# A change to a kernel

A Trainium2 kernel in raw Bass. Each change is traced through the code before it is run; then its result is given, and at the end why.

## The inputs

From the reference program:

~~~python
kernel_name = 'mk_flamingo_gated_d2_seqx_r8_ba0e2f'
~~~

The reference program's inputs, by name, type and shape:

~~~text
x: float32 [8, 56, 128]
ctx_1024: float32 [8, 1500, 128]
g_xattn: float32 [2]
g_ffn: float32 [2]
L0_ffn_w_q: float32 [128, 1024]
L0_ffn_keys: float32 [8, 32, 2, 64]
L0_ffn_w_down: float32 [8192, 128]
L0_ffn_w_up: float32 [8192, 128]
L1_xattn_Wq: float32 [128, 128]
L1_xattn_bq: float32 [128]
L1_xattn_Wk: float32 [128, 128]
L1_xattn_bk: float32 [128]
L1_xattn_Wv: float32 [128, 128]
L1_xattn_bv: float32 [128]
L1_xattn_Wo: float32 [128, 128]
L1_xattn_bo: float32 [128]
L1_ffn_W_router: float32 [128, 8]
L1_ffn_b_router: float32 [8]
L1_ffn_W1: float32 [8, 128, 512]
L1_ffn_b1: float32 [8, 512]
L1_ffn_W2: float32 [8, 512, 128]
L1_ffn_b2: float32 [8, 128]
~~~

## The kernel

This version passes the check below. Parts that the changes do not touch are left out, as marked.

~~~python
from contextlib import ExitStack
import concourse.bass as bass
from concourse import mybir
ALU = mybir.AluOpType
ACT = mybir.ActivationFunctionType
AX_X = mybir.AxisListType.X
F32 = mybir.dt.float32
BF16 = mybir.dt.bfloat16
F16 = mybir.dt.float16
I32 = mybir.dt.int32
U32 = mybir.dt.uint32
P = 128
BIG = 1.0e20
EPS = 1.0e-5
def view(ap, dims, offset=0):
    return bass.AP(tensor=ap.tensor, offset=ap.offset + offset, ap=[list(ap.ap[0])] + dims)
def build_gated_layers(nc, x_T, ctx_T, ctx_nat, g_xattn, g_ffn, weights, fold_w, w_tab, W1, W2, out):
    NB, NJ, D = out.shape
    NI = ctx_T.shape[1] // NB
    TOK = NB * NJ
    LB = P // NB
    C = 100
    NS = NI // C
    assert NS * C == NI and NS < LB and D == P
    BS = LB * (NJ + NS - 2)
    assert NI <= 2048
    STEPS = NJ + NS - 1
    PADJ = NS - 1
    JW = NJ + PADJ
    SLOT = C + 1
    OFF = float(NS * SLOT + 1)
    NEVER = 4096.0
    assert 2 * LB * SLOT - OFF <= 2048
    PIECE = 500
    NPIECE = NI // PIECE
    SPP = PIECE // C
    PAIRS = NB // 2
    UN = NPIECE * PAIRS
    J64 = P // 2
    SQ_RING, D_RING = 3, 3
    TB = 5
    NTB = STEPS // TB
    assert NTB * TB == STEPS
    KRING = 4
    STORES = 8
    VALUE_BANKS = (0, 1, 4, 5, 6, 7)
    EARLY_VALUES = 16
    DT_STEPS = PIECE // C
    NHK, NK = 8, 32
    FOLD = fold_w.shape[1] // 3 * 2
    NH = 16
    DH = D // NH
    HQ = NH * NJ
    NCH = -(-NI // P)
    VT, VTW = NH // 2, 2 * DH + 1
    VW = VT * VTW
    UNITS = NH // 2 * NPIECE
    PRODUCTS = ((0, 0), (1, 0), (2, 0), (0, 2), (0, 1), (1, 1))
    NPR = len(PRODUCTS) * 2 * DH
    KPIECE = 375
    KPB = NI // KPIECE
    NKP = NB * KPB
    KBANKS = (4, 5, 6, 7)
    KEYS_OF_CHUNK = [0, 1] + 7 * [3] + 5 * [2]
    KEY_STEPS = [range(sum(KEYS_OF_CHUNK[:k]), sum(KEYS_OF_CHUNK[:k + 1])) for k in range(NTB)]
    assert KPIECE * KPB == NI and KRING == len(KBANKS) and NKP == sum(KEYS_OF_CHUNK)
    MAXROW_AT = 10
    LEAD = 4
    DUE = [min(3 * (g + 1), 2 * (g + 1) + LEAD, (NB - 1) * UNITS) for g in range(NB * NCH)]
    assert all(DUE[b * NCH + MAXROW_AT - 1] >= (b + 1) * UNITS for b in range(NB - 1))
    NE, F = W1.shape[0], W1.shape[2]
    FC = F // P
    TT = TOK // 4
    CUT = 3 * TT
    LN_COLS = ((0, TOK),) + 3 * ((0, CUT), (CUT, TOK))
    LN_BANK = (0, 0, 7, 0, 3, 0, 3)
    PAIR_COLS = ((0, 2 * NJ), (2 * NJ, TOK))
    CODES = [(k * TB, TB) for k in range(NTB - 1)] + [(STEPS - TB, TB - 1), (STEPS - 1, 1)]
    NCODES = len(CODES)
    TILES = (range(3), range(3, 4))
    assert CUT % NJ == 0
    with ExitStack() as ctx:
        def sb(name, shape, dt=F32):
            return ctx.enter_context(nc.sbuf_tensor(name, shape, dt))
        def sem(name):
            return ctx.enter_context(nc.semaphore(name))
        banks = ctx.enter_context(nc.psum_tensor("banks", [P, 8, 512], F32))
        ps = [banks[:, i, :] for i in range(8)]
        ctxT = sb("ctxT", [P, NB * NI])
        N_DIST, N_NAT, N_JUMP, N_R = NB * BS + P, 4 * NS * D, NJ * C, (STEPS + 1) * SLOT
# ... lines 91 to 95 left out
        N_B = TB * C
        NVALS = NCH * NB * VW + 32
# ... lines 98 to 100 left out
        KQW = -(-3 * KPIECE // 2)
# ... lines 102 to 106 left out
        NW = NS * D
# ... lines 108 to 114 left out
        R = arena[:, o_R:]
        mring = work[:, 0:2 * N_B]
        dts = work[:, 2 * N_B:4 * N_B]
# ... lines 118 to 125 left out
        def later(rows, n, dt=F32):
            nonlocal taken
            words = n if dt == F32 else -(-n // 2)
            ap = work[0:rows, taken:taken + words]
            taken += words
            assert taken <= 10 * N_B + TB * SLOT
            return ap if dt == F32 else ap.bitcast(dt)
# ... lines 133 to 141 left out
        ident = sb("ident", [P, P])
        wts = sb("wts", [P, weights.shape[1]])
        at = 0
        def weight(n):
            nonlocal at
            at += n
            return wts[:, at - n:at]
# ... lines 149 to 153 left out
        key_parts = nc.dram_tensor("key_parts", (NB, 3, P, NI), BF16, kind="Internal").ap()
        G = 2 * DH
# ... lines 156 to 170 left out
        ZW = STEPS + 1
        zt = mring[:, 0:NB * ZW].rearrange("p (b j) -> p b j", b=NB)
        hit_at = mring[:, NB * ZW:NB * ZW + 2 * SLOT]
        EB = work[0:C, 6 * N_B:6 * N_B + NB * ZW // 2].bitcast(F16).rearrange("c (b j) -> c b j", b=NB)
        assert NB * ZW + 2 * SLOT <= 2 * N_B and NB * ZW <= 2 * N_B
        EDGES = NJ + 1
# ... lines 177 to 184 left out
        U = work[:, 8 * N_B:8 * N_B + NB // 2 * D].rearrange("p (t d) -> p t d", d=D)
# ... lines 186 to 202 left out
        SUM_BANK = (6, 7, 5, 4)
# ... lines 204 to 219 left out
        KPW = NH // 2 * NI // 2
        kp_words = [ctxT[:, 0:KPW], ctxT[:, KPW:2 * KPW], arena[:, o_kp:o_kp + KPW]]
        KP = [w.bitcast(BF16).rearrange("p (m i) -> p m i", m=NH // 2) for w in kp_words]
        assert o_kp + 4 * NHK * 2 * D <= o_R + N_R and KPW <= 4 * NHK * 2 * D
        QP = arena[:, o_att + 2 * HQ:o_att + 6 * HQ].bitcast(BF16).rearrange(
# ... lines 225 to 227 left out
        QS = later(P, 3 * 2 * TOK, BF16).rearrange("p (x n) -> p x n", x=3)
# ... lines 229 to 233 left out
        both = arena[:, o_att + 6 * HQ:o_att + 6 * HQ + 8 * NJ]
# ... lines 235 to 241 left out
        OAB = QS.rearrange("p x n -> p (x n)").bitcast(F32)[:, 0:2 * TOK].rearrange("p (a n) -> p a n", a=2)
# ... lines 243 to 281 left out
        s_turn = sem("distances_turned")
        s_dot = sem("dots_ready")
        s_d2 = sem("squared_distances_ready")
        s_dist = sem("distances_ready")
        s_dt = sem("distances_by_lane")
        s_dtc = sem("distances_by_lane_copied")
        s_scan = sem("column_scanned")
# ... lines 289 to 376 left out
        def piece(a, u):
            n, g = u // PAIRS, u % PAIRS
            return a.rearrange("p (b i) -> p b i", b=NB)[:, 2 * g:2 * g + 2, n * PIECE:(n + 1) * PIECE]
        def rises_of(k):
            o = N_B - C if k == NCODES - 1 else 0
            return rises[:, o:o + CODES[k][1] * C]
        def left_of(k):
            return left_last[:, :] if k == NCODES - 1 else left[k % 2][:, 0:CODES[k][1] * C]
# ... lines 385 to 392 left out
            def store_keys(n):
                sp.wait_ge(s_kx[2], n + 1)
                i = n % KPB * KPIECE
                sp.dma_start(key_parts[n // KPB, :, :, i:i + KPIECE].rearrange("x p i -> p x i"),
                             kq[n % STORES]).then_inc(s_kd[n % STORES], 16)
# ... lines 398 to 409 left out
            def load_key_parts(b):
                for c, (kx, _) in enumerate(PRODUCTS):
                    if b < 2 and c >= 2:
                        sp.wait_ge(s_kpl[b][c % 2], 16 * (c // 2))
                    sp.dma_start(KP[b % 3][c:NPR:len(PRODUCTS), :, :],
                                 key_parts[b, kx].rearrange("(m r) i -> r m i", r=2 * DH)
                                 ).then_inc(s_kpl[b % 3][c % 2], 16)
# ... lines 417 to 434 left out
        def _(pool):
            n = 0
            def done(ins):
                nonlocal n
                n += 1
                ins.then_inc(s_pool, 1)
            done(nc.gpsimd.memset(ident[:, :], 0.0))
            done(nc.gpsimd.iota(pidx[:, :], [[1, 1]], base=0, channel_multiplier=1))
            done(nc.gpsimd.memset(first[:, :], 0.0))
# ... lines 444 to 446 left out
            done(nc.gpsimd.iota(rowc2[:, :], [[2 * SLOT, NS]], base=2 - int(OFF), channel_multiplier=2,
                                allow_small_or_imprecise_dtypes=True))
            pool.wait_ge(s_pool, n)
            done(nc.gpsimd.affine_select(out=ident[:, :], in_=ident[:, :], compare_op=ALU.not_equal, fill=1.0,
                                         base=0, pattern=[[-1, P]], channel_multiplier=1))
            done(nc.gpsimd.affine_select(out=first[:, :], in_=first[:, :], compare_op=ALU.not_equal, fill=1.0,
                                         base=0, pattern=[[-LB, NB]], channel_multiplier=1))
            bv_ = blk[:, :].rearrange("p (b s) -> p b s", s=LB)
            done(nc.gpsimd.affine_select(out=bv_, in_=bv_, compare_op=ALU.is_ge, fill=0.0,
                                         base=0, pattern=[[-LB, NB], [0, LB]], channel_multiplier=1))
            pool.wait_ge(s_pool, n)
            nc.gpsimd.affine_select(out=bv_, in_=bv_, compare_op=ALU.is_ge, fill=0.0,
                                    base=LB - 1, pattern=[[LB, NB], [0, LB]], channel_multiplier=-1
                                    ).then_inc(s_const, 1)
            s_t = s_tabs
            done2 = lambda ins: ins.then_inc(s_t, 1)
            pool.wait_ge(s_lane32, 1)
            done2(nc.gpsimd.tensor_scalar(mk[:, 0:1], l32[:, :], float(DH), None, ALU.is_lt))
            done2(nc.gpsimd.tensor_scalar(mk2[:, :], l32[:, :], float(2 * DH), None, ALU.is_lt))
            pool.wait_ge(s_t, 2)
            done2(nc.gpsimd.tensor_tensor(mk[:, 1:2], mk2[:, :], mk[:, 0:1], ALU.subtract))
            done2(nc.gpsimd.tensor_scalar(mku[:, :], mk2[:, :], -1.0, 1.0, ALU.mult, ALU.add))
            pool.wait_ge(s_dt, NTB)
            for r in range(STORES):
                pool.wait_ge(s_kd[r], 16 * len(range(r, NKP, STORES)))
            vt = vals[:, 0:NCH * NB * VW].rearrange("p (c g w) -> p c g w", g=VT, w=VTW)
            nc.gpsimd.memset(vt[:, :, :, 2 * DH], 1.0).then_inc(s_vz, 1)
            nc.gpsimd.memset(vals[:, NCH * NB * VW:], 0.0).then_inc(s_vz, 1)
            nc.gpsimd.memset(vt[:, NCH - 1::NCH, 0, 0:32 - VTW], 0.0).then_inc(s_vz, 1)
            pool.wait_ge(s_hit, 1)
            nc.gpsimd.memset(U, 0.0).then_inc(s_laid, 1)
            nc.gpsimd.tensor_copy(rows16x, rowc2[:, :].unsqueeze(2).broadcast_to([C, NS, EDGES])).then_inc(s_laid, 1)
            pool.wait_ge(s_ebc, 2)
            done2(nc.gpsimd.iota(kiota, [[0, 2 * NHK], [1, NK]], base=-NK, channel_multiplier=0,
                                 allow_small_or_imprecise_dtypes=True))
            for t in range(4):
                pool.wait_ge(s_idx, t + 1)
                for h in range(NHK):
                    c = t * NHK + h
                    nc.gpsimd.indirect_dma_start(
                        out=gath[:, t, h, :], out_offset=None, in_=w_tab[:, :],
                        in_offset=bass.IndirectOffsetOnAxis(ap=idx[:, c:c + 1], axis=0)).then_inc(s_gath[t], 16)
            pool.wait_ge(s_t, 5)
            done2(nc.gpsimd.memset(QP[NPR:P, :, :, :], 0.0))
            pool.wait_ge(s_t, 6)
            done2(nc.gpsimd.memset(sel, 0.0))
            done2(nc.gpsimd.memset(identb, 0.0))
            pool.wait_ge(s_t, 8)
            selv = sel.rearrange("p (t m) -> p t m", m=32)
            done2(nc.gpsimd.affine_select(out=selv, in_=selv, compare_op=ALU.not_equal, fill=1.0, base=-2 * DH,
                                          pattern=[[-32, 4], [0, 32]], channel_multiplier=1))
            done2(nc.gpsimd.affine_select(out=identb, in_=identb, compare_op=ALU.not_equal, fill=1.0, base=0,
                                          pattern=[[-1, P]], channel_multiplier=1))
            pool.wait_ge(s_t, 10)
            pool.wait_ge(s_ex, NB // 2)
            nc.gpsimd.memset(ctxT[NPR:P, 0:2 * KPW], 1.0 + 0x3F80 / 2.0 ** 23).then_inc(s_one, 1)
            pool.wait_ge(s_otok, 4)
            pool.wait_ge(s_one, 1)
            nc.gpsimd.memset(kp_words[2][NPR:P, :], 1.0 + 0x3F80 / 2.0 ** 23).then_inc(s_one, 1)
            pool.wait_ge(s_one, 2)
            nc.gpsimd.iota(eiota[:, :, :], [[0, 4], [1, NE]], base=-NE, channel_multiplier=0,
                           allow_small_or_imprecise_dtypes=True).then_inc(s_et, 1)
            nc.gpsimd.memset(sele, 0.0).then_inc(s_et, 1)
            for part in range(3):
                pool.wait_ge(s_et, 2 + part)
                nc.gpsimd.affine_select(out=sele, in_=sele, compare_op=ALU.not_equal, fill=1.0, base=-part * NE,
                                        pattern=[[-1, NE], [0, P]], channel_multiplier=1).then_inc(s_et, 1)
            pool.wait_ge(s_t, 10)
            steps = 0
            def step(ins):
                nonlocal steps
                steps += 1
                ins.then_inc(s_nst, 1)
                pool.wait_ge(s_nst, steps)
            half = lambda i: nd[:, i, :]
            for b in range(NB - 1):
                pool.wait_ge(s_dnc, b + 1)
                step(nc.gpsimd.tensor_tensor(
                    masked[:, :].rearrange("p (x m q) -> p x m q", m=2, q=NJ),
# ... lines 526 to 530 left out
                nc.gpsimd.tensor_tensor(half(1), half(1), mku[:, 0:1].broadcast_to([P, 2 * NJ]), ALU.add
                                        ).then_inc(s_ndm, 1)
                pool.wait_ge(s_rcp, b + 1)
                step(nc.gpsimd.tensor_tensor(half(0), half(0), half(1), ALU.mult))
                nc.gpsimd.tensor_tensor(OAB[:, :, b * NJ:(b + 1) * NJ], half(0).rearrange("p (a q) -> p a q", a=2),
# ... lines 536 to 538 left out
        def _(act):
# ... lines 540 to 543 left out
            def squares(u):
                act.wait_ge(s_ctx[u], 16)
                if u >= SQ_RING:
                    act.wait_ge(s_dot, u - SQ_RING + 1)
                nc.scalar.activation(sqT[:, u % SQ_RING, :, :], piece(ctxT, u), ACT.Square).then_inc(s_sq, 1)
            def dist_of(u):
                n, g = u // PAIRS, u % PAIRS
                act.wait_ge(s_turn, u + 1)
                nc.scalar.activation(view(dist[:, :], [[JW, SPP], [BS, 2], [1, NJ]], 2 * g * BS + n * SPP * JW + PADJ),
                                     view(ps[2 + 4 * (u % 2)][0:C, :], [[P, SPP], [J64, 2], [1, NJ]]), ACT.Sqrt
                                     ).then_inc(s_dist, 1)
            squares(0)
            act.wait_ge(s_mw, 1)
            for i, (lo, hi) in enumerate(PAIR_COLS):
                act.wait_ge(s_var, i + 1)
                nc.scalar.activation(rstd[:, lo:hi], ps[i][:, lo:hi], ACT.Sqrt, bias=epsc[:, 0:1]).then_inc(s_std, 1)
            squares(1)
            squares(2)
            def lane_distances(q):
                act.wait_ge(s_dt, q + 1)
                if q >= 2:
                    act.wait_ge(s_scan, DT_STEPS * (q - 1))
                nc.scalar.activation(dts[:, (q % 2) * PIECE:(q % 2 + 1) * PIECE], ps[q % 2][:, 0:PIECE],
                                     ACT.Copy).then_inc(s_dtc, 1)
            def key_step(n):
                if n < NKP:
                    act.wait_ge(s_kp, n + 1)
                    if n >= STORES:
                        act.wait_ge(s_kd[n % STORES], 16 * (n // STORES))
                    nc.scalar.activation(kq[n % STORES][:, 0, :], ps[KBANKS[n % KRING]][:, 0:KPIECE], ACT.Identity,
                                         bias=cols[:, 1:2]).then_inc(s_kx[0], 1)
                for x in (1, 2):
                    m = n - x
                    if 0 <= m < NKP:
                        act.wait_ge(s_kr[x - 1], m + 1)
                        nc.scalar.activation(kq[m % STORES][:, x, :], ps[KBANKS[m % KRING]][:, 0:KPIECE], ACT.Identity,
                                             bias=cols[:, 1:2]).then_inc(s_kx[x], 1)
            def rise_signs(k):
                act.wait_ge(s_rise, k + 1)
                if k >= 1:
                    act.wait_ge(s_nv, min(k, NTB - 1))
                nc.scalar.activation(rises_of(k), rise[k % 2][:, 0:CODES[k][1] * C], ACT.Sign).then_inc(s_sgn, 1)
            for u in range(UN):
                if u % PAIRS == 1 and u > 1:
                    lane_distances(u // PAIRS - 1)
                dist_of(u)
                if u + SQ_RING < UN:
                    squares(u + SQ_RING)
            lane_distances(2)
            rise_signs(0)
            act.wait_ge(s_w, 16)
            key_step(0)
            lane_distances(3)
            for k in range(2, NTB):
                for i in KEY_STEPS[k]:
                    key_step(i)
                    if i == KEY_STEPS[k][0]:
                        rise_signs(k - 1)
                if k + 2 < NTB:
                    lane_distances(k + 2)
            rise_signs(NTB - 1)
            rise_signs(NTB)
            for n in range(NKP, NKP + 2):
                key_step(n)
# ... lines 608 to 611 left out
            for n in range(NCH // 4 * NB):
                b, i = n // (NCH // 4), n % (NCH // 4)
                act.wait_ge(s_vp, n + 1)
                tail = NI - (NCH - 1) * P if i == NCH // 4 - 1 else P
                for r, c0, c1 in ((P, 0, 4),) if tail == P else ((P, 0, 3), (tail, 3, 4)):
                    dst = vals[0:r, (b * NCH + 4 * i + c0) * VW:(b * NCH + 4 * i + c1) * VW].rearrange(
                        "p (c g w) -> p c g w", g=VT, w=VTW)
# ... lines 619 to 623 left out
            def path_sums(g):
                act.wait_ge(s_ex, g + 1)
                for par in range(2):
                    nc.scalar.activation(U[64 * par:64 * par + NJ, g, :], ps[SUM_BANK[g]][64 * par:64 * par + NJ, 0:D],
                                         ACT.Copy).then_inc(s_u, 1)
            for step in range(2):
                act.wait_ge(s_fold, step + 1)
                nc.scalar.activation(fold[:, :], ps[3], ACT.Copy).then_inc(s_fold_sb, 1)
            for g in range(NB // 2):
                path_sums(g)
            def deviation(k):
                lo, hi = LN_COLS[k]
                act.wait_ge(s_var, k)
                nc.scalar.activation(rstd[:, lo:hi], ps[LN_BANK[k]][:, lo:hi], ACT.Sqrt, bias=epsc[:, 0:1]
                                     ).then_inc(s_std, 1)
            for part, tiles in enumerate(TILES):
                act.wait_ge(s_xnk, part + 1)
                t0, t1 = tiles[0], tiles[-1] + 1
                nc.scalar.activation(x_tok[:, t0:t1, :], ps[4 + part][0:TT, t0 * D:t1 * D].rearrange(
                    "p (t d) -> p t d", d=D), ACT.Copy).then_inc(s_xnc, 1)
            act.wait_ge(s_sq2, 1)
            nc.scalar.activation(ssq[:, :], ssq[:, :], ACT.Sqrt, bias=epsc[0:TT, 0:1], scale=1.0 / D
                                 ).then_inc(s_dtok, 1)
            def gelu(t):
                if t == 0:
                    act.wait_ge(s_rtok, 1)
                act.wait_ge(s_hcol, t + 1)
                nc.scalar.activation(hcol[:, t, :], hcol[:, t, :], ACT.Gelu, scale=rtok[:, t:t + 1]
                                     ).then_inc(s_gelu, 1)
# ... lines 653 to 656 left out
            def maxima_rows(b):
                act.wait_ge(s_nmt, b + 1)
                nc.scalar.activation(QP[NPR:NPR + 3, :, b, :], maxrows[b % 2], ACT.Copy).then_inc(s_nmc, 1)
            def head_sums(b):
                act.wait_ge(s_pv, NCH * (b + 1))
                if b >= 1:
                    act.wait_ge(s_ob, b)
                nc.scalar.activation(Osb.rearrange("p a m q -> p (a m q)"), ps[6 + b % 2][:, 0:4 * NJ], ACT.Copy
                                     ).then_inc(s_oc, 1)
            def denominators(b):
                act.wait_ge(s_den, b + 1)
                nc.scalar.activation(both[:, 4 * NJ:8 * NJ], ps[6 + b % 2][:, 256:256 + 4 * NJ], ACT.Copy
                                     ).then_inc(s_dnc, 1)
            def query_rows(half, m, bank):
                act.wait_ge(s_ql, half * NH // 2 + m + 1)
                nc.scalar.activation(QP[0:NPR, m, half * NB // 2:(half + 1) * NB // 2, :],
                                     ps[bank][0:NPR, 0:TOK].rearrange("p (b n) -> p b n", n=2 * NJ), ACT.Copy
                                     ).then_inc(s_qpa, 1)
# ... lines 675 to 701 left out
            def hidden(i):
                act.wait_ge(s_h, i + 1)
                if i >= 4:
                    act.wait_ge(s_yu, i - 3)
                nc.scalar.activation(hT[:, i % 4, :], ps[5 + i % 2][:, 0:TOK], ACT.Relu, bias=b1s[:, i:i + 1]
                                     ).then_inc(s_hc, 1)
# ... lines 708 to 713 left out
            act.wait_ge(s_wtT, 1)
            nc.scalar.activation(wT, ps[2].bitcast(BF16)[0:3 * NE, 0:TOK], ACT.Copy).then_inc(s_wtc, 1)
            for e in range(NE):
                if e + 1 < NE:
                    hidden(FC * (e + 1))
                act.wait_ge(s_wb, e + 1)
                if e >= 2:
                    act.wait_ge(s_yc, e - 1)
                nc.scalar.activation(wBs[:, e % 2, :], ps[3 + e % 2][:, 0:TOK], ACT.Copy).then_inc(s_wbc, 1)
                if e + 1 < NE:
                    for i in range(1, FC):
# ... lines 725 to 729 left out
        def _(ve):
            n = 0
            def link(ins):
                nonlocal n
                n += 1
                ins.then_inc(s_dve, 1)
                ve.wait_ge(s_dve, n)
# ... lines 737 to 766 left out
            def centre(k):
                lo, hi = LN_COLS[k]
                ve.wait_ge(s_mean, k)
                link(nc.vector.tensor_tensor(xc[:, lo:hi], xT[:, lo:hi], ps[LN_BANK[k]][:, lo:hi], ALU.subtract))
                nc.vector.tensor_tensor(xsq[:, lo:hi], xc[:, lo:hi], xc[:, lo:hi], ALU.mult).then_inc(s_cen, 1)
            def scale(k):
                lo, hi = LN_COLS[k]
                ve.wait_ge(s_std, k)
                link(nc.vector.reciprocal(rstd[:, lo:hi], rstd[:, lo:hi]))
                nc.vector.tensor_tensor(xnT[:, lo:hi], xc[:, lo:hi], rstd[:, lo:hi], ALU.mult).then_inc(s_xn, 1)
# ... lines 777 to 796 left out
            ve.wait_ge(s_bb, 1)
            nc.vector.tensor_copy(bbc[:, :], ps[7][:, 0:PAIRS]).then_inc(s_bbe, 1)
            ve.wait_ge(s_bbe, 1)
            def d2_of(u):
                ve.wait_ge(s_dot, u + 1)
                if u >= D_RING:
                    ve.wait_ge(s_turn, u - D_RING + 1)
                g = u % PAIRS
                nc.vector.tensor_scalar(sd[:, u % D_RING, :], ps[4 + u % 2][:, 0:PIECE], bbc[:, g:g + 1], 0.0,
                                        ALU.add, ALU.max).then_inc(s_d2, 1)
# ... lines 807 to 809 left out
                def add_alignment(part):
                    t0, t1 = TILES[part][0], TILES[part][-1] + 1
                    ve.wait_ge(s_uT, part + 1)
                    x4 = xT[:, :].rearrange("p (t a j) -> p t a j", a=2, j=NJ)[:, t0:t1, :, :]
                    nc.vector.scalar_tensor_tensor(
                        out=x4, in0=ps[(3, 6)[part]][:, :].rearrange("p (t a j) -> p t a j", a=2, j=64)[
                            :, t0:t1, :, 0:NJ], scalar=gt[:, 0:1], in1=x4, op0=ALU.mult, op1=ALU.add
                        ).then_inc(s_xr, 1)
                    ve.wait_ge(s_xr, part + 1)
# ... lines 819 to 859 left out
                def down(t):
                    ve.wait_ge(s_gath[t], 16 * NHK)
                    link(nc.vector.tensor_tensor(pr, gath[:, t, :, 0:D], x_tok[:, t, :].unsqueeze(1).broadcast_to(
                        [TT, NHK, D]), ALU.mult))
                    nc.vector.tensor_reduce(hcol[:, t, :], pr, AX_X, ALU.add).then_inc(s_hcol, 1)
                    ve.wait_ge(s_hcol, t + 1)
                def up(t):
                    ve.wait_ge(s_gelu, t + 1)
                    link(nc.vector.tensor_tensor(hcol[:, t, :], hcol[:, t, :], score[:, t, :], ALU.mult))
                    link(nc.vector.tensor_tensor(pr, gath[:, t, :, D:], hcol[:, t, :].unsqueeze(2).broadcast_to(
                        [TT, NHK, D]), ALU.mult))
                    nc.vector.tensor_reduce(x_tok[:, t, :], view(prod[0:TT, :], [[1, D], [D, NHK]]), AX_X, ALU.add
                                            ).then_inc(s_otok, 1)
                    ve.wait_ge(s_otok, t + 1)
                def add_memory(part):
                    lo, hi = LN_COLS[3 + part]
                    ve.wait_ge(s_oT, part + 1)
                    nc.vector.scalar_tensor_tensor(out=xT[:, lo:hi], in0=ps[(1, 6)[part]][:, lo:hi], scalar=gt[:, 2:3],
                                                   in1=xT[:, lo:hi], op0=ALU.mult, op1=ALU.add).then_inc(s_xr, 1)
                    ve.wait_ge(s_xr, 3 + part)
# ... lines 880 to 909 left out
                def reduce_scores(b, u):
                    k = b * UNITS + u
                    ve.wait_ge(s_s1, k + 1)
                    nc.vector.tensor_reduce(mx3[:, b % 2, u // NPIECE, u % NPIECE:u % NPIECE + 1],
                                            ps[k % 2][0:2 * NJ, 0:PIECE], AX_X, ALU.max
                                            ).then_inc(s_mx, 1)
                def reduce_pair(m):
                    ve.wait_ge(s_s1, NPIECE * (m + 1))
                    b0 = NPIECE * (m % 2)
                    nc.vector.tensor_reduce(mx3[:, 0, m, :], banks[0:2 * NJ, b0:b0 + NPIECE, 0:PIECE], AX_X,
                                            ALU.max).then_inc(s_mx, NPIECE)
# ... lines 921 to 937 left out
                def invert(b):
                    ve.wait_ge(s_ndm, b + 1)
                    nc.vector.reciprocal(nd[:, 1, :], nd[:, 1, :]).then_inc(s_rcp, 1)
# ... lines 941 to 962 left out
                def chained(ins):
                    nonlocal n
                    n += 1
                    ins.then_inc(s_dve, 1)
# ... lines 967 to 980 left out
                def add_attention(part):
                    lo, hi = LN_COLS[5 + part]
                    ve.wait_ge(s_wo, part + 1)
                    link(nc.vector.tensor_scalar(xc[:, lo:hi], ps[1][:, lo:hi], cols[:, 2:3], None, ALU.add))
                    nc.vector.scalar_tensor_tensor(out=xT[:, lo:hi], in0=xc[:, lo:hi], scalar=gt[:, 1:2],
                                                   in1=xT[:, lo:hi], op0=ALU.mult, op1=ALU.add).then_inc(s_xr, 1)
                    ve.wait_ge(s_xr, 5 + part)
# ... lines 988 to 999 left out
            def expert_layer():
# ... lines 1001 to 1030 left out
                for e in range(NE):
                    ve.wait_ge(s_yu, FC * (e + 1))
                    ve.wait_ge(s_wbc, e + 1)
                    dst = xsq if e == 0 else xc
                    ins = nc.vector.scalar_tensor_tensor(
                        out=dst[:, :], in0=ps[7 if e % 2 else 0][:, 0:TOK], scalar=b2s[:, e:e + 1],
                        in1=wBs[:, e % 2, :], op0=ALU.add, op1=ALU.mult)
                    ins.then_inc(s_yc, 1)
# ... lines 1039 to 1043 left out
            shift = [LB - 1] + list(range(LB - 1)) + [2 * LB - 1] + list(range(LB, 2 * LB - 1))
            three = lambda a: a.rearrange("p (t c) -> p t c", c=C)
            def jump_inputs(k):
                t, n = CODES[k]
                nc.vector.tensor_tensor(three(left_of(k)), R_slot(t, n, 1, C), R_slot(t, n, 0, C), ALU.is_lt)
                nc.vector.tensor_tensor(three(rise[k % 2][:, 0:n * C]), R_slot(t + 1, n, 0, C),
                                        three(mring[:, t % (2 * TB) * C:(t % (2 * TB) + n) * C]), ALU.subtract
                                        ).then_inc(s_rise, 1)
            def rows_not_left(k):
                n = CODES[k][1]
                ve.wait_ge(s_sgn, k + 1)
                nc.vector.tensor_tensor(never[k % 2][:, 0:n * C], rises_of(k), left_of(k), ALU.is_lt
                                        ).then_inc(s_nv, 1)
            def jump_targets(k):
                t, n = CODES[k]
                ve.wait_ge(s_code, k + 1)
                nc.vector.tensor_tensor_scan(where[:, t * SLOT:(t + n) * SLOT], gate[:, 0:n * SLOT],
                                             ps[3 - k % 2][:, 0:n * SLOT], 0.0, ALU.add, ALU.max).then_inc(s_carry, 1)
            D2_AT = {1: (6,), 3: (7,), 5: (8, 9), 7: (10,), 8: (11,)}
            for t in range(STEPS):
                for u in D2_AT.get(t, ()):
                    d2_of(u)
                m = mring[:, (t % (2 * TB)) * C:(t % (2 * TB) + 1) * C]
                if t >= 1:
                    ve.wait_ge(s_scan, t)
                nc.vector.tensor_tensor(m, R_slot(t, 1, 1, C), R_slot(t, 1, 0, C), ALU.min)
                link(nc.vector.stream_shuffle(R_slot(t + 1, 1, 0, 1), R_slot(t, 1, C, 1), shift))
                if t % DT_STEPS == 0:
                    ve.wait_ge(s_dtc, t // DT_STEPS + 1)
                d = dts[:, (t % (2 * DT_STEPS)) * C:(t % (2 * DT_STEPS) + 1) * C]
                nc.vector.tensor_tensor_scan(view(R, [[1, C]], (t + 1) * SLOT + 1), m, d,
                                             R[:, (t + 1) * SLOT:(t + 1) * SLOT + 1], ALU.min, ALU.add
                                             ).then_inc(s_scan, 1)
                if t % TB == 0 and t >= 2 * TB:
                    rows_not_left(t // TB - 2)
                if t % TB == 1 and t >= TB:
                    jump_inputs(t // TB - 1)
                if t == STEPS - 2:
                    rows_not_left(NTB - 2)
                    ve.wait_ge(s_scan, t + 1)
                    ve.wait_ge(s_code, NTB - 2)
                    jump_inputs(NTB - 1)
                if t % TB == 4 and t >= 2 * TB:
                    jump_targets(t // TB - 2)
            ve.wait_ge(s_scan, STEPS)
            rows_not_left(NTB - 1)
            jump_inputs(NTB)
            jump_targets(NTB - 2)
            rows_not_left(NTB)
            jump_targets(NTB - 1)
            jump_targets(NTB)
            nc.vector.tensor_scalar(zt[:, :, 0:1], first[:, :].unsqueeze(2), -OFF, None, ALU.mult)
            ve.wait_ge(s_carry, NCODES)
            for t in range(STEPS - 1, 0, -1):
                if t < STEPS - 1:
                    ve.wait_ge(s_hop, STEPS - 1 - t)
                e = e_last[:, 0:1] if t == STEPS - 1 else ps[2][:, t:t + 1]
                nc.vector.scalar_tensor_tensor(
                    out=hit_at.rearrange("p (c k) -> p c k", k=2),
# ... lines 1103 to 1111 left out
            def edges_less_rows(g):
                ve.wait_ge(s_ebc, g // 2 + 1)
                nc.vector.tensor_tensor(
                    above[g % 2][:, :, 0:EDGES * NS].rearrange("c b (s x) -> c b s x", s=NS),
                    bass.AP(tensor=EB.tensor, offset=EB.offset + 2 * g * ZW,
                            ap=[EB.ap[0], [ZW, 2], [1, NS], [1, EDGES]]),
                    rows16x.unsqueeze(1).broadcast_to([C, 2, NS, EDGES]), ALU.subtract
                    ).then_inc(s_above, 1)
            def edges_not_above(g):
                ve.wait_ge(s_above, g + 1)
                if g:
                    ve.wait_ge(s_pm, 2 * g)
                nc.vector.tensor_scalar(begun, above[g % 2][:, :, 0:EDGES * NS], 0.0, None, ALU.is_le
                                        ).then_inc(s_begun, 1)
            def path_masks(g):
                ve.wait_ge(s_begun, g + 1)
                if g >= 2:
                    ve.wait_ge(s_ex, g - 1)
                for par in range(2):
                    nc.vector.scalar_tensor_tensor(
                        out=Pm[:, g % 2, :, par * NJ:(par + 1) * NJ],
                        in0=above[g % 2][:, par, 0:EDGES * NS].rearrange("c (s x) -> c s x", s=NS)[:, :, 1:EDGES],
                        scalar=0.0, in1=begun[:, par, :].rearrange("c (s x) -> c s x", s=NS)[:, :, 0:NJ],
                        op0=ALU.is_ge, op1=ALU.mult
                        ).then_inc(s_pm, 1)
# ... lines 1137 to 1153 left out
        def _(pe):
            def mean_of(k):
                lo, hi = LN_COLS[k]
                nc.tensor.matmul(ps[LN_BANK[k]][:, lo:hi], meanw[:, :], xT[:, lo:hi], start=True, stop=True
                                 ).then_inc(s_mean, 1)
            def variance_of(k):
                lo, hi = LN_COLS[k]
                pe.wait_ge(s_cen, k + 1)
                nc.tensor.matmul(ps[LN_BANK[k]][:, lo:hi], meanw[:, :], xsq[:, lo:hi], start=True, stop=True
                                 ).then_inc(s_var, 1)
            def dots(u):
                n, g = u // PAIRS, u % PAIRS
                pe.wait_ge(s_ctx[u], 16)
                if u < 2:
                    pe.wait_ge(s_xm, u + 1)
                else:
                    pe.wait_ge(s_d2, u - 1)
                for h in range(2):
                    nc.tensor.matmul(ps[4 + u % 2][h * J64:(h + 1) * J64, 0:PIECE], xm2[:, 2 * g + h, :],
                                     piece(ctxT, u)[:, h, :], start=True, stop=False, skip_group_check=True)
                pe.wait_ge(s_sq, u + 1)
                for h in range(2):
                    last = nc.tensor.matmul(ps[4 + u % 2][h * J64:(h + 1) * J64, 0:PIECE], ones[:, 0:J64],
                                            sqT[:, u % SQ_RING, h, :], start=False, stop=True,
                                            skip_group_check=True)
                last.then_inc(s_dot, 1)
            def turn(u):
                pe.wait_ge(s_d2, u + 1)
                if u >= 2:
                    pe.wait_ge(s_dist, u - 1)
                for s in range(SPP):
                    last = nc.tensor.transpose(view(ps[2 + 4 * (u % 2)][0:C, :], [[1, P]], s * P),
                                               sd[:, u % D_RING, s * C:(s + 1) * C], ident[:, :])
                last.then_inc(s_turn, 1)
            def keep_busy(bank, n, cols=TB * C):
                for _ in range(n):
                    nc.tensor.matmul(bank[:, 0:cols], one16[:, :], steps16[:, 0:cols], start=True, stop=True,
                                     skip_group_check=True)
            pe.wait_ge(s_mw, 1)
            pe.wait_ge(s_x, 16)
            for i, (lo, hi) in enumerate(PAIR_COLS):
                nc.tensor.matmul(ps[i][:, lo:hi], meanw[:, :], xT[:, lo:hi], start=True, stop=True).then_inc(s_mean, 1)
            for i, (lo, hi) in enumerate(PAIR_COLS):
                pe.wait_ge(s_cen, i + 1)
                nc.tensor.matmul(ps[i][:, lo:hi], meanw[:, :], xsq[:, lo:hi], start=True, stop=True).then_inc(s_var, 1)
            dots(0)
            pe.wait_ge(s_cen, 3)
            for g in range(PAIRS):
                last = nc.tensor.matmul(ps[7][:, g:g + 1], xn2[:, 2 * g:2 * g + 2, :].rearrange("p b j -> p (b j)"),
                                        ones[:, 0:1], start=True, stop=True)
            last.then_inc(s_bb, 1)
            pe.wait_ge(s_pool, 9)
            pe.wait_ge(s_const, 3)
            def lane_columns(q):
                if q >= 2:
                    pe.wait_ge(s_dtc, q - 1)
                for i in range(DT_STEPS):
                    t = q * DT_STEPS + i
                    src = view(dist[:, :], [[JW - 1, P]], t + PADJ)
                    last = nc.tensor.transpose(ps[q % 2][:, i * C:(i + 1) * C], src, ident[0:C, 0:C])
                last.then_inc(s_dt, 1)
            def keys_of(n):
                if n >= KRING:
                    pe.wait_ge(s_kx[2], n - KRING + 1)
                nc.tensor.matmul(ps[KBANKS[n % KRING]][:, 0:KPIECE], Wk_sb[:, :],
                                 ctxT[:, n * KPIECE:(n + 1) * KPIECE], start=True, stop=False,
                                 skip_group_check=True).then_inc(s_kp, 1)
            def take_off(n, x):
                pe.wait_ge(s_kx[x], n + 1)
                nc.tensor.matmul(ps[KBANKS[n % KRING]][:, 0:KPIECE], minusb[:, :], kq[n % STORES][:, x, :],
                                 start=False, stop=(x == 1), skip_group_check=True).then_inc(s_kr[x], 1)
            def key_step(n):
                if n + 1 < NKP:
                    keys_of(n + 1)
                if n < NKP:
                    take_off(n, 0)
                if n >= 1:
                    take_off(n - 1, 1)
            def jump_codes(k):
                pe.wait_ge(s_nv, k + 1)
                if k >= 2:
                    pe.wait_ge(s_carry, k - 1)
                bank, n = ps[3 - k % 2], CODES[k][1]
                inner = view(bank, [[SLOT, n], [1, C]], 1)
                nc.tensor.matmul(bank[:, 0:n * SLOT], one16[:, :], steps16[:, 0:n * SLOT], start=True, stop=False,
                                 skip_group_check=True)
                nc.tensor.matmul(inner, one16[:, :], left_of(k), start=False, stop=False,
                                 skip_group_check=True)
                nc.tensor.matmul(inner, never16[:, :], never[k % 2][:, 0:n * C], start=False, stop=True,
                                 skip_group_check=True).then_inc(s_code, 1)
            def value(i):
                n, k = i // 4, i % 4
                b, c = i // NCH, i % NCH
                if k == 0 and n >= 6:
                    pe.wait_ge(s_vc, n - 5)
                rows = min(P, NI - c * P)
                last = nc.tensor.matmul(ps[VALUE_BANKS[n % 6]][0:rows, k * D:(k + 1) * D],
                                        ctxT[:, b * NI + c * P:b * NI + c * P + rows], Wv_sb, start=True, stop=True)
                if k == 3:
                    last.then_inc(s_vp, 1)
            for u in range(1, UN):
                dots(u)
                turn(u - 1)
                if u % PAIRS == 1 and u > 1:
                    pe.wait_ge(s_dist, u - 1)
                    lane_columns(u // PAIRS - 1)
            turn(UN - 1)
            pe.wait_ge(s_w, 16)
            pe.wait_ge(s_blk, 1)
            pe.wait_ge(s_dist, UN)
            lane_columns(2)
            keys_of(0)
            key_step(0)
            lane_columns(3)
            for k in range(2, NTB):
                for i in KEY_STEPS[k]:
                    key_step(i)
                    if i == KEY_STEPS[k][0]:
                        jump_codes(k - 2)
                if k + 2 < NTB:
                    lane_columns(k + 2)
                if k >= NTB - 2:
                    pe.wait_ge(s_dtc, k + 1)
                    for i in range(4 * (k + 2 - NTB), 4 * (k + 3 - NTB)):
                        value(i)
            jump_codes(NTB - 2)
            pe.wait_ge(s_kx[2], NKP - 3)
            for i in range(8, 12):
                value(i)
            jump_codes(NTB - 1)
            pe.wait_ge(s_kx[2], NKP - 2)
            for i in range(12, 14):
                value(i)
            jump_codes(NTB)
            key_step(NKP)
            for i in range(14, EARLY_VALUES):
# ... lines 1290 to 1336 left out
            def sums_transposed(part):
                pe.wait_ge(s_u, 2 * (TILES[part][-1] + 1))
                for t in TILES[part]:
                    last = nc.tensor.transpose(ps[(3, 6)[part]][:, t * P:(t + 1) * P], U[:, t, :], ident[:, :])
                last.then_inc(s_uT, 1)
            def similarities(t):
                nc.tensor.matmul(ps[t][0:TT, :], xT[:, t * TT:(t + 1) * TT], fold[:, :],
                                 start=True, stop=True).then_inc(s_sim, 1)
            def tokens(part):
                for t in TILES[part]:
                    last = nc.tensor.matmul(ps[4 + part][0:TT, t * D:(t + 1) * D], xT[:, t * TT:(t + 1) * TT],
                                            cmat[:, :], start=True, stop=True)
                last.then_inc(s_xnk, 1)
# ... lines 1350 to 1367 left out
            for part, tiles in enumerate(TILES):
# ... lines 1369 to 1380 left out
                nc.tensor.matmul(ps[2][:, lo:hi], Wq_sb, xc[:, lo:hi], start=True, stop=True).then_inc(s_q, 1)
            def query_rows(half, m, bank):
                n0 = half * TOK
                for x in range(3):
                    last = nc.tensor.matmul(ps[bank][0:NPR, 0:TOK], picks[:, m, x, :], QS[:, x, n0:n0 + TOK],
                                            start=(x == 0), stop=(x == 2))
                last.then_inc(s_ql, 1)
# ... lines 1388 to 1396 left out
            def project_output(part):
                lo, hi = LN_COLS[5 + part]
                pe.wait_ge(s_ob, hi // NJ)
                for half in range(2):
                    last = nc.tensor.matmul(ps[1][:, lo:hi], WoAB[:, half, :], OAB[:, half, lo:hi],
                                            start=(half == 0), stop=(half == 1))
                last.then_inc(s_wo, 1)
# ... lines 1404 to 1417 left out
            def maxima_to_rows(b):
                pe.wait_ge(s_np, b + 1)
                if b >= 2:
                    pe.wait_ge(s_ob, b - 1)
                for pair in range(NH // 2):
                    last = nc.tensor.transpose(maxrows[b % 2][:, pair, :], npart[:, pair, :],
                                               identb[0:2 * NJ, 0:2 * NJ])
                last.then_inc(s_nmt, 1)
# ... lines 1426 to 1506 left out
            def hidden(i):
                e, c = i // FC, i % FC
                if i >= 2:
                    pe.wait_ge(s_hc, i - 1)
                nc.tensor.matmul(ps[5 + i % 2][:, 0:TOK], W1s[:, e, c * P:(c + 1) * P], xnT[:, :],
                                 start=True, stop=True).then_inc(s_h, 1)
            def output(i):
                e, c = i // FC, i % FC
                pe.wait_ge(s_hc, i + 1)
                if c == 0 and e >= 2:
                    pe.wait_ge(s_yc, e - 1)
                nc.tensor.matmul(ps[7 if e % 2 else 0][:, 0:TOK], W2s[:, i, :], hT[:, i % 4, :],
                                     start=(c == 0), stop=(c == FC - 1)).then_inc(s_yu, 1)
# ... lines 1520 to 1546 left out
_INS = ["x_T", "ctx_T", "ctx_nat", "g_xattn", "g_ffn", "weights", "fold_w", "w_tab", "L1_ffn_W1", "L1_ffn_W2"]
def laid_weights(inputs, np):
    v = lambda name: np.asarray(inputs["L1_" + name], np.float32)
    WoAB, bvAB = np.zeros((P, 2, P), np.float32), np.zeros((P, 2), np.float32)
    Wo, bv = v("xattn_Wo").reshape(2, 4, 16, P), v("xattn_bv").reshape(2, 4, 16)
    for half in range(2):
        for q in range(4):
            WoAB[32 * q:32 * q + 16, half], bvAB[32 * q:32 * q + 16, half] = Wo[half, q], bv[half, q]
    NE = v("ffn_b2").shape[0]
    return np.concatenate([
        v("xattn_Wk"), np.stack([v("xattn_bq"), v("xattn_bk"), v("xattn_bo")], axis=1), v("xattn_Wq"), v("xattn_Wv"),
        WoAB.reshape(P, -1), bvAB, v("ffn_W_router"), v("ffn_b1").reshape(NE, -1, P).transpose(2, 0, 1).reshape(P, -1),
        v("ffn_b2").T, np.tile(v("ffn_b_router"), (P, 1))], axis=1)
def laid_fold(inputs, np):
    keys = np.asarray(inputs["L0_ffn_keys"], np.float32)
    kt = np.zeros((2, 64, 2, 4, 2, 32), np.float32)
    for a in range(2):
        kt[a, :, :, :, a, :] = keys.reshape(4, 2, 32, 2, 64)[:, a].transpose(3, 2, 0, 1)
    wq = np.asarray(inputs["L0_ffn_w_q"]).reshape(P, -1, P).transpose(2, 1, 0)
    return np.concatenate([wq.reshape(P, -1), kt.reshape(P, -1)], axis=1)
def kernel(**inputs):
# ... lines 1568 to 1580 left out
    for name in _INS:
        a = np.ascontiguousarray(laid[name])
        arrays[f"in_{name}"] = a
        args.append(nc.dram_tensor(f"in_{name}", a.shape, mybir.dt.from_np(a.dtype), kind="ExternalInput").ap())
    shape = np.asarray(inputs["x"]).shape
    args.append(nc.dram_tensor("out_x", shape, mybir.dt.float32, kind="ExternalOutput").ap())
# ... lines 1587 to 1590 left out
~~~

## The check

Each version is built for the chip and then run in the instruction-level simulator with its race detector on. The run must end, and the outputs must be finite and agree with the reference within bounds. A version can fail by a data race, a semaphore race, a deadlock, NaN or inf, wrong values, a read of memory that it has not written, or a refusal by the build. The simulator fills memory that was never written with NaN and refuses most reads of bytes that still belong to an earlier tile.

## Change 1, to the kernel above

~~~diff
--- before.py
+++ after.py
@@ -61,6 +61,8 @@
     KPB = NI // KPIECE
     NKP = NB * KPB
     KBANKS = (4, 5, 6, 7)
+    SPLIT = 3
+    lanes_done = lambda q: q + min(q, SPLIT)
     KEYS_OF_CHUNK = [0, 1] + 7 * [3] + 5 * [2]
     KEY_STEPS = [range(sum(KEYS_OF_CHUNK[:k]), sum(KEYS_OF_CHUNK[:k + 1])) for k in range(NTB)]
     assert KPIECE * KPB == NI and KRING == len(KBANKS) and NKP == sum(KEYS_OF_CHUNK)
@@ -466,7 +468,7 @@
             pool.wait_ge(s_t, 2)
             done2(nc.gpsimd.tensor_tensor(mk[:, 1:2], mk2[:, :], mk[:, 0:1], ALU.subtract))
             done2(nc.gpsimd.tensor_scalar(mku[:, :], mk2[:, :], -1.0, 1.0, ALU.mult, ALU.add))
-            pool.wait_ge(s_dt, NTB)
+            pool.wait_ge(s_dt, lanes_done(NTB))
             for r in range(STORES):
                 pool.wait_ge(s_kd[r], 16 * len(range(r, NKP, STORES)))
             vt = vals[:, 0:NCH * NB * VW].rearrange("p (c g w) -> p c g w", g=VT, w=VTW)
@@ -560,11 +562,14 @@
             squares(1)
             squares(2)
             def lane_distances(q):
-                act.wait_ge(s_dt, q + 1)
-                if q >= 2:
-                    act.wait_ge(s_scan, DT_STEPS * (q - 1))
-                nc.scalar.activation(dts[:, (q % 2) * PIECE:(q % 2 + 1) * PIECE], ps[q % 2][:, 0:PIECE],
-                                     ACT.Copy).then_inc(s_dtc, 1)
+                parts = ((0, C), (C, PIECE)) if q < SPLIT else ((0, PIECE),)
+                for i, (lo, hi) in enumerate(parts):
+                    act.wait_ge(s_dt, lanes_done(q) + 1 + i)
+                    if q >= 2 and i == 0:
+                        act.wait_ge(s_scan, DT_STEPS * (q - 1))
+                    src = ps[3] if q < SPLIT and i == 0 else ps[q % 2]
+                    nc.scalar.activation(dts[:, (q % 2) * PIECE + lo:(q % 2) * PIECE + hi], src[:, lo:hi],
+                                         ACT.Copy).then_inc(s_dtc, 1)
             def key_step(n):
                 if n < NKP:
                     act.wait_ge(s_kp, n + 1)
@@ -584,7 +589,7 @@
                     act.wait_ge(s_nv, min(k, NTB - 1))
                 nc.scalar.activation(rises_of(k), rise[k % 2][:, 0:CODES[k][1] * C], ACT.Sign).then_inc(s_sgn, 1)
             for u in range(UN):
-                if u % PAIRS == 1 and u > 1:
+                if u % PAIRS == 0 and u > 1:
                     lane_distances(u // PAIRS - 1)
                 dist_of(u)
                 if u + SQ_RING < UN:
@@ -1059,7 +1064,7 @@
                 ve.wait_ge(s_code, k + 1)
                 nc.vector.tensor_tensor_scan(where[:, t * SLOT:(t + n) * SLOT], gate[:, 0:n * SLOT],
                                              ps[3 - k % 2][:, 0:n * SLOT], 0.0, ALU.add, ALU.max).then_inc(s_carry, 1)
-            D2_AT = {1: (6,), 3: (7,), 5: (8, 9), 7: (10,), 8: (11,)}
+            D2_AT = {1: (6,), 3: (7,), 5: (8,), 6: (9,), 7: (10,), 9: (11,)}
             for t in range(STEPS):
                 for u in D2_AT.get(t, ()):
                     d2_of(u)
@@ -1069,7 +1074,9 @@
                 nc.vector.tensor_tensor(m, R_slot(t, 1, 1, C), R_slot(t, 1, 0, C), ALU.min)
                 link(nc.vector.stream_shuffle(R_slot(t + 1, 1, 0, 1), R_slot(t, 1, C, 1), shift))
                 if t % DT_STEPS == 0:
-                    ve.wait_ge(s_dtc, t // DT_STEPS + 1)
+                    ve.wait_ge(s_dtc, lanes_done(t // DT_STEPS) + 1)
+                if t % DT_STEPS == 1 and t < SPLIT * DT_STEPS:
+                    ve.wait_ge(s_dtc, lanes_done(t // DT_STEPS + 1))
                 d = dts[:, (t % (2 * DT_STEPS)) * C:(t % (2 * DT_STEPS) + 1) * C]
                 nc.vector.tensor_tensor_scan(view(R, [[1, C]], (t + 1) * SLOT + 1), m, d,
                                              R[:, (t + 1) * SLOT:(t + 1) * SLOT + 1], ALU.min, ALU.add
@@ -1161,7 +1168,7 @@
                 pe.wait_ge(s_cen, k + 1)
                 nc.tensor.matmul(ps[LN_BANK[k]][:, lo:hi], meanw[:, :], xsq[:, lo:hi], start=True, stop=True
                                  ).then_inc(s_var, 1)
-            def dots(u):
+            def dots(u, between=lambda: None):
                 n, g = u // PAIRS, u % PAIRS
                 pe.wait_ge(s_ctx[u], 16)
                 if u < 2:
@@ -1171,6 +1178,7 @@
                 for h in range(2):
                     nc.tensor.matmul(ps[4 + u % 2][h * J64:(h + 1) * J64, 0:PIECE], xm2[:, 2 * g + h, :],
                                      piece(ctxT, u)[:, h, :], start=True, stop=False, skip_group_check=True)
+                between()
                 pe.wait_ge(s_sq, u + 1)
                 for h in range(2):
                     last = nc.tensor.matmul(ps[4 + u % 2][h * J64:(h + 1) * J64, 0:PIECE], ones[:, 0:J64],
@@ -1206,11 +1214,16 @@
             pe.wait_ge(s_const, 3)
             def lane_columns(q):
                 if q >= 2:
-                    pe.wait_ge(s_dtc, q - 1)
+                    pe.wait_ge(s_dtc, lanes_done(q - 1))
+                if 1 <= q < SPLIT:
+                    pe.wait_ge(s_dtc, lanes_done(q - 1) + 1)
                 for i in range(DT_STEPS):
                     t = q * DT_STEPS + i
                     src = view(dist[:, :], [[JW - 1, P]], t + PADJ)
-                    last = nc.tensor.transpose(ps[q % 2][:, i * C:(i + 1) * C], src, ident[0:C, 0:C])
+                    bank = ps[3] if q < SPLIT and i == 0 else ps[q % 2]
+                    last = nc.tensor.transpose(bank[:, i * C:(i + 1) * C], src, ident[0:C, 0:C])
+                    if i == 0 and q < SPLIT:
+                        last.then_inc(s_dt, 1)
                 last.then_inc(s_dt, 1)
             def keys_of(n):
                 if n >= KRING:
@@ -1251,12 +1264,15 @@
                                         ctxT[:, b * NI + c * P:b * NI + c * P + rows], Wv_sb, start=True, stop=True)
                 if k == 3:
                     last.then_inc(s_vp, 1)
+            def lanes_of_piece(n):
+                pe.wait_ge(s_dist, PAIRS * (n + 1))
+                lane_columns(n)
             for u in range(1, UN):
-                dots(u)
+                if u % PAIRS == 1 and u > 1:
+                    dots(u, lambda: lanes_of_piece(u // PAIRS - 1))
+                else:
+                    dots(u)
                 turn(u - 1)
-                if u % PAIRS == 1 and u > 1:
-                    pe.wait_ge(s_dist, u - 1)
-                    lane_columns(u // PAIRS - 1)
             turn(UN - 1)
             pe.wait_ge(s_w, 16)
             pe.wait_ge(s_blk, 1)
@@ -1273,7 +1289,7 @@
                 if k + 2 < NTB:
                     lane_columns(k + 2)
                 if k >= NTB - 2:
-                    pe.wait_ge(s_dtc, k + 1)
+                    pe.wait_ge(s_dtc, lanes_done(k + 1))
                     for i in range(4 * (k + 2 - NTB), 4 * (k + 3 - NTB)):
                         value(i)
             jump_codes(NTB - 2)
~~~

### Trace

1. The hunks in order.
 - Constants: `SPLIT = 3` and `lanes_done(q) = q + min(q, SPLIT)`, giving 0, 2, 4, 6, 7, 8 and so on.
 - GpSimd: the wait on `s_dt` becomes `lanes_done(NTB)`.
 - ScalarE `lane_distances`: lanes 0 to 2 are copied in two parts, the first from `ps[3]`. The call moves from `u % PAIRS == 1` to `== 0`.
 - VectorE: `D2_AT` moves units 9 and 11 later. The `s_dtc` waits are renumbered and one is added at `t % DT_STEPS == 1`.
 - TensorE: `dots` gains `between`. `lane_columns` writes its first column block to `ps[3]` for q < 3 and has an additional increment and wait. `lanes_of_piece` replaces the call after `turn`. The late `s_dtc` wait is renumbered.

2. Sizes. The asserts fit NB = 8, LB = 16, NI = 1500, NS = 15, PAIRS = 4, NPIECE = 3, UN = 12. `KEYS_OF_CHUNK` has 14 entries summing to 32 = NKP, so NTB = 14, STEPS = 70, NJ = 56, JW = 70, BS = 1104 = 16·69. DT_STEPS = 5.

3. Count of `s_dt`. For q = 0, 1, 2 there is an increment at i = 0 and one on the last transpose at i = 4; for q ≥ 3 there is one. Totals after lane q are 2, 4, 6, 7, ..., 17. ScalarE waits `lanes_done(q) + 1 + i`: 1 and 2 for lane 0, 3 and 4 for lane 1, 5 and 6 for lane 2, 7 for lane 3, 17 for lane 13. GpSimd waits 17, the full total. The Trainium skill's TensorE page says matmuls complete in program order, so each value names a definite set of finished transposes.

4. Count of `s_dtc`. ScalarE alone raises it, with the same totals. VectorE at t = 0, 5, 10 waits 1, 3, 5, the first column block of that lane. At t = 1, 6, 11 it waits 2, 4, 6, the remaining four. At t = 15 it waits 7, at t = 65 it waits 17. The scan at t reads `dts` columns `(t % 10) * C` onward, so t % 5 == 0 touches only the first 100 words of a half. These match the written parts `lo:hi` = 0:100 and 100:500. TensorE's late waits are 16 at k = 12 and 17 at k = 13, meaning lanes 12 and 13 are copied before `value` reuses banks 0 and 1. They agree with the old 13 and 14.

5. Does reuse of `ps[3]` inside `lane_columns` race? Lane 1 waits `lanes_done(0) + 1` = 1: the first part of lane 0 has been read. Lane 2 waits 3: the first part of lane 1 has been read. Lane 2 into `ps[0]` waits 2, lane 3 into `ps[1]` waits 4, and both mean the whole earlier lane in that bank was read. ScalarE reading bank 3 while TensorE writes bank 0 or 1 is a pair of different banks.

6. Does `jump_codes(0)`, which writes `ps[3 - 0]`, collide with the ScalarE read of lane 2's first part? `lane_columns(3)` before it only waits 4, which does not cover value 5. `jump_codes(0)` however waits `s_nv` ≥ 1. That comes from `rows_not_left(0)` at t = 10, issued after `ve.wait_ge(s_dtc, lanes_done(2) + 1)` = 5 in the same iteration; it also waits `s_sgn` ≥ 1, from a `rise_signs(0)` placed after `lane_distances(2)` on ScalarE. The read of bank 3 is therefore finished. Before lane 0, the printed users of PSUM are banks 0 and 1 (statistics), 2 and 6 (turn), 4 and 5 (dots), 7 (`bbc`); nothing printed uses 3.

7. Are the distances present for the earlier read? The source is offset `p*69 + t + 14`, which for lane (b, s) is row s at j = t − s. Lane 0 (t = 0..4) needs s ≤ 4, piece 0; `lanes_of_piece(0)` waits `s_dist` ≥ 4, units 0 to 3. Lane 1 needs s ≤ 9 and waits 8. Lane 2 needs s ≤ 14 and waits UN = 12. Larger s lands in the 14 padding columns, which `dist_of` does not write; their initial fill is in lines left out. The waits `s_pool` 9 and `s_const` 3 still precede the read. The waits that no longer precede lane 0 are `s_sq` ≥ 6 and `s_d2` ≥ 5, neither of which produces `dist`.

8. Does `between` break the open sum? At u = 5 and u = 9 the open bank is `ps[5]`. The transposes go to `ps[3]` and `ps[0]` or `ps[1]`. The skill's PSUM page confines the clearing of written-bits to the bank being written, so the later `start=False` matmuls still add. The lambda runs at once, with u = 5 or 9, calling lane 0 or 1.

9. Deadlock, first trip. At u = 5 TensorE waits `s_d2` ≥ 4, then `s_dist` ≥ 4; `dist_of(3)` needs `turn(3)`, issued at u = 4. ScalarE at u = 4 sits in `lane_distances(0)` before `dist_of(4)` and `squares(7)`. TensorE needs `squares(5)`, issued after `dist_of(2)`, so nothing is owed. `turn(4)` follows and frees `dist_of(4)`. VectorE's d2 calls before the loop stand in left-out lines 807–809; `D2_AT` begins at unit 6.

10. Second trip. `dots(9)` waits `s_d2` ≥ 8, raised by `d2_of(7)` at t = 3, which needs only `dots(7)` and `turn(4)`. `s_dist` ≥ 8 needs `turn(7)`, issued at u = 8. At t = 5, `d2_of(8)` needs `s_dot` ≥ 9, issued before `dots(9)`, and then `s_dtc` ≥ 3 follows from lane 1. At t = 6, `d2_of(9)` needs `s_dot` ≥ 10; the tail of `dots(9)` needs `squares(9)`, from ScalarE's u = 6. The old placement at t = 5 would have stood ahead of this same-lane wait; the move is consistent.

11. Last trip. t = 7: `d2_of(10)` needs `dots(10)`, which needs `s_d2` ≥ 9. `dots(11)` needs `squares(11)`, after `dist_of(8)`, after `turn(8)`, after `d2_of(8)`: all earlier. t = 9: `d2_of(11)` needs `s_dot` 12 and `s_turn` 9. Then `turn(11)`, `dist_of(11)`, `lane_columns(2)`, and ScalarE's copy with `s_scan` ≥ 5, already met at t = 9. At t = 10, `s_dtc` 5 arrives; no scan past t = 9 is needed for it. The chain ends without a cycle.

12. `dts` reuse: lane 2 overwrites the half of lane 0 after `s_scan` ≥ 5; its second part follows on ScalarE's strict FIFO. Lane 1 writes the untouched half. The `sd` ring: `d2_of(11)` waits `s_turn` ≥ 9, so the slot last held by unit 8 is free. Operands are fp32 copies from PSUM to SBUF at word-aligned offsets, which ScalarE may do.

13. Weighing. Left-out lines might hold another `s_dt` or `s_dtc` wait; the printed ones are all renumbered. The riskiest new access is bank 3 shared between lane 2's first block and `jump_codes(0)`, closed by `pe.wait_ge(s_nv, k + 1)` behind VectorE's wait of `s_dtc` ≥ 5. No fault was met, so the forecast is a pass.

Verdict before the run: it passes the check (chance of passing: 88 in 100).

### Result

The version failed with a data race.

~~~text
PsumBankConflict: PSUM bank conflict (core 0): Activation READ(banks) and the earlier PE WRITE(banks) both use PSUM bank 3, partitions 0-31, and nothing orders them: the earlier instruction is PE instruction #62 and engine Activation is only synchronized with PE instructions through #51.
Prior Instruction I-3061 :  PE Matmult out=[dt.float32@banks_set+1536:[[4096, 100], [1, 128]]] in=[dt.float32@ident_set:[[128, 128], [1, 128]], dt.float32@arena_set+20540:[[29411, 128], [1, 100]]] start_tensor_calc=True stop_tensor_calc=True is_transpose=True tile_size=(128, 128) tile_position=(0, 0)  update:S[distances_turned]++1
Current Instruction I-505 : ACT Activation wait:S[distances_by_lane]>=1 out=[dt.float32@work_set+1000:[[5505, 128], [1, 100]]] in=[dt.float32@banks_set+1536:[[4096, 128], [1, 100]], 0, 1, 0] func=ActivationFunctionType.Copy  update:S[distances_by_lane_copied]++1
~~~

## Trying a fix

ScalarE reads bank 3 in `lane_distances(0)`, knowing TensorE only through #51, the first transpose of `lane_columns(0)`. Then come four transposes to #55, two `dots(5)` matmuls to #57 and the five of `turn(4)` to #62. `turn` starts in `ps[2]`, but its fifth block has offset 4*128 = 512, so it writes `banks`+1536, bank 3. It waits only for `s_d2` and `s_dist`, not for the copy. The change's choice of `ps[3]` sets this off; `turn(8)` repeats it at lane 1. Steps 5 and 6 of the trace missed the spill. The first block needs a bank outside `turn`'s 2, 3, 6, 7 and `dots`' 4, 5. The lanes' other bank serves without stalling `turn`, provided lanes 1 to 3 wait for the whole preceding lane's copies.

~~~diff
--- before.py
+++ after.py
@@ -568,5 +568,5 @@
                     if q >= 2 and i == 0:
                         act.wait_ge(s_scan, DT_STEPS * (q - 1))
-                    src = ps[3] if q < SPLIT and i == 0 else ps[q % 2]
+                    src = ps[(q + 1) % 2] if q < SPLIT and i == 0 else ps[q % 2]
                     nc.scalar.activation(dts[:, (q % 2) * PIECE + lo:(q % 2) * PIECE + hi], src[:, lo:hi],
                                          ACT.Copy).then_inc(s_dtc, 1)
@@ -1216,10 +1216,10 @@
                 if q >= 2:
                     pe.wait_ge(s_dtc, lanes_done(q - 1))
-                if 1 <= q < SPLIT:
-                    pe.wait_ge(s_dtc, lanes_done(q - 1) + 1)
+                if 1 <= q <= SPLIT:
+                    pe.wait_ge(s_dtc, lanes_done(q))
                 for i in range(DT_STEPS):
                     t = q * DT_STEPS + i
                     src = view(dist[:, :], [[JW - 1, P]], t + PADJ)
-                    bank = ps[3] if q < SPLIT and i == 0 else ps[q % 2]
+                    bank = ps[(q + 1) % 2] if q < SPLIT and i == 0 else ps[q % 2]
                     last = nc.tensor.transpose(bank[:, i * C:(i + 1) * C], src, ident[0:C, 0:C])
                     if i == 0 and q < SPLIT:
~~~

Lane blocks now use only banks 0 and 1. Waits of 2, 4 and 6 cover every bank that lanes 1, 2 and 3 overwrite. Waits on `s_dist` at lanes 1 and 2, and on `s_kx[0]` before lane 3, already imply those copies, so no cycle is added. Bank 1 is used earlier than before, but its statistics were read before `dots(5)`. Left-out users and a second fault hidden by the first remain as risks. Chance of passing: 88 in 100.

The patched version passed the check.

The run confirms that the conflict is gone and that nothing else fails; the patched version was not run on a chip. The patch cures the fault and keeps the split copies and the early lanes. Lane 3's wait of 6 is one count more than bank 1 needs, since 5 covers lane 2's first block. It costs no order: `take_off(0, 0)` already waits for `s_kx[0]` behind both copies.

## Why change 1 failed

The deciding rule is in the code: `turn` spans 640 words against a 512-word bank, and `turn(4)` waits `s_d2` ≥ 5 and `s_dist` ≥ 3, neither of which covers ScalarE's copy. Before the change, lanes stayed in banks 0 and 1. A chip could be harmed: the Trainium skill's PSUM page says two engines in one bank and quadrant at once raise `PSUM_COLLISION`, and even without overlap `turn(4)` can overwrite the block before it is copied.

The trace in hindsight. Step 6 went wrong: "2 and 6 (turn)" and "nothing printed uses 3". It took the bank from `ps[2 + 4 * (u % 2)]` and never multiplied out `s * P` for s = 4. Even turns use banks 2 and 3, odd turns 6 and 7, and `dist_of` reads the same span.

Step 5 checked reuse of bank 3 only among lanes. Step 9 named `turn(4)` but looked at it for deadlock only. Step 13 therefore ranked `jump_codes(0)` as the riskiest sharer of bank 3 and found no fault.

In the patched version the lanes are back in banks 0 and 1, and bank 3 passes between `turn` and `dist_of` under `s_turn` and `s_dist`. The semaphore totals in steps 3 and 4 recount correctly.

Step 7 has a smaller slip that has no part in the failure: "Larger s lands in the 14 padding columns" leaves out s = 15, which is past the NS = 15 rows. At t = 0 it reads offset 15*69 + 14 = 1049, which is row 14 at j = 55, a word that `dist_of` writes with piece 2, after lane 0. Before the change, too, lane 0 read this word ahead of piece 2, and the patched version passes with it.

To carry over. When a change gives a PSUM bank a new user, multiply out the largest offset of every hand-built `view` on the neighbouring banks, since it may run past its named bank. Then check that every two accesses to one bank and quadrant by different engines are ordered, by a wait of their own or through others: later writers and readers after the new user, and the new user after the earlier ones.
